# Edge phase: building the destination one-hot on the scalar engine, keeping the lane row in PSUM, and accumulating messages in two banks instead of three

A Trainium2 kernel in raw Bass, reviewed for correctness before it was run.

## The reference

~~~python
import numpy as np
import jax
import jax.numpy as jnp
def _softmax(x, axis=-1):
    return jax.nn.softmax(x, axis=axis)
def _gelu(x):
    return jax.nn.gelu(x, approximate=True)
def _silu(x):
    return jax.nn.silu(x)
def _sigmoid(x):
    return jax.nn.sigmoid(x)
def _layernorm(x, axis=-1, eps=1e-05):
    m = jnp.mean(x, axis=axis, keepdims=True)
    v = jnp.var(x, axis=axis, keepdims=True)
    return (x - m) / jnp.sqrt(v + eps)
def _scatter_add(tgt, idx, src, axis=0):
    return tgt.at[idx].add(src)
def _segment_sum(src, seg, n):
    return jax.ops.segment_sum(src, seg, n)
kernel_name = 'mk_gnn_resnorm_d1_gnn_r8_4b4870'
def setup_inputs(seed: int=0):
    np.random.seed(seed)
    _w = jnp.asarray
    def _rec_inputs():
        import jax
        import jax.numpy as jnp
        _gk = jax.random.key(seed)
        x = -0.0006008 + 1.001 * jax.random.normal(jax.random.fold_in(_gk, 1), (6250, 128), jnp.float32)
        src = jax.random.randint(jax.random.fold_in(_gk, 2), (200000,), 0, 6250, jnp.int32)
        dst = jax.random.randint(jax.random.fold_in(_gk, 3), (200000,), 0, 6250, jnp.int32)
        _o = jnp.argsort(dst, stable=True)
        src = src[_o]
        dst = dst[_o]
        edge_type_32 = jax.random.randint(jax.random.fold_in(_gk, 12), (200000,), 0, 32, jnp.int32)
        node_type_16 = jax.random.randint(jax.random.fold_in(_gk, 13), (6250,), 0, 16, jnp.int32)
        return (x, src, dst, edge_type_32, node_type_16)
    x, src, dst, edge_type_32, node_type_16 = _rec_inputs()
    def _L0_gnn_setup():
        import jax, jax.numpy as jnp
        import numpy as np
        N = 2500
        E = 40000
        DIN = 128
        HID = 128
        H = 8
        HS = HID // H
        NT = 16
        RT = 32
        L = 2
        OUT = 128
        SQRT_D = float(np.sqrt(HS))
        def typed_linear(x, t, W):
            y_all = jnp.einsum('nd,tdo->nto', x, W)
            return jnp.take_along_axis(y_all, t[:, None, None], axis=1)[:, 0]
        def edge_softmax(a, dst, n):
            amax = jax.ops.segment_max(a, dst, num_segments=n)
            ex = jnp.exp(a - amax[dst])
            s = jax.ops.segment_sum(ex, dst, num_segments=n)
            return ex / s[dst]
        def gt_layer(x, ntype, etype, src, dst, Wk, Wq, Wv, Wa, Watt, Wmsg, pri, skip, g, b):
            n = x.shape[0]
            k = typed_linear(x, ntype, Wk).reshape(n, H, HS)
            q = typed_linear(x, ntype, Wq).reshape(n, H, HS)
            v = typed_linear(x, ntype, Wv).reshape(n, H, HS)
            kT = jnp.einsum('nhd,htdo->nhto', k, Watt)
            vT = jnp.einsum('nhd,htdo->nhto', v, Wmsg)
            kw = kT[src, :, etype]
            m = vT[src, :, etype]
            a = jnp.einsum('ehd,ehd->eh', kw, q[dst]) * pri[:, etype].T / SQRT_D
            att = edge_softmax(a, dst, n)
            msg = (m * att[:, :, None]).reshape(-1, H * HS)
            hag = jax.ops.segment_sum(msg, dst, num_segments=n)
            h = jax.nn.silu(typed_linear(hag, ntype, Wa))
            alpha = jax.nn.sigmoid(skip[ntype])[:, None]
            h = h * alpha + x * (1.0 - alpha)
            mu = jnp.mean(h, axis=-1, keepdims=True)
            var = jnp.mean((h - mu) ** 2, axis=-1, keepdims=True)
            return (h - mu) * jax.lax.rsqrt(var + 1e-05) * g + b
        key = jax.random.key(seed)
        ks = jax.random.split(key, 16)
        f32 = jnp.float32
        return {'x': jax.random.normal(ks[0], (N, DIN), f32), 'ntype': jax.random.randint(ks[1], (N,), 0, NT), 'etype': jax.random.randint(ks[2], (E,), 0, RT), 'src': jax.random.randint(ks[3], (E,), 0, N), 'dst': jax.random.randint(ks[4], (E,), 0, N), 'Wk': jax.random.normal(ks[5], (L, NT, DIN, HID), f32) / np.sqrt(DIN), 'Wq': jax.random.normal(ks[6], (L, NT, DIN, HID), f32) / np.sqrt(DIN), 'Wv': jax.random.normal(ks[7], (L, NT, DIN, HID), f32) / np.sqrt(DIN), 'Wa': jax.random.normal(ks[8], (L, NT, HID, HID), f32) / np.sqrt(HID), 'Watt': jax.random.normal(ks[9], (L, H, RT, HS, HS), f32) / np.sqrt(HS), 'Wmsg': jax.random.normal(ks[10], (L, H, RT, HS, HS), f32) / np.sqrt(HS), 'pri': jnp.ones((L, H, RT), f32), 'skip': jnp.ones((L, NT), f32), 'ln_g': jnp.ones((L, HID), f32), 'ln_b': jnp.zeros((L, HID), f32), 'ff_w': jax.random.normal(ks[11], (HID, OUT), f32) / np.sqrt(HID), 'ff_b': jnp.zeros((OUT,), f32)}
    _L0_gnn_all = _L0_gnn_setup()
    _L0_gnn_in = {k: v for k, v in _L0_gnn_all.items() if k in ('Wk', 'Wq', 'Wv', 'Wa', 'Watt', 'Wmsg', 'pri', 'skip', 'ln_g', 'ln_b', 'ff_w', 'ff_b')}
    del _L0_gnn_all
    return {'x': x, 'src': src, 'dst': dst, 'edge_type_32': edge_type_32, 'node_type_16': node_type_16, 'L0_gnn_Wk': _L0_gnn_in['Wk'], 'L0_gnn_Wq': _L0_gnn_in['Wq'], 'L0_gnn_Wv': _L0_gnn_in['Wv'], 'L0_gnn_Wa': _L0_gnn_in['Wa'], 'L0_gnn_Watt': _L0_gnn_in['Watt'], 'L0_gnn_Wmsg': _L0_gnn_in['Wmsg'], 'L0_gnn_pri': _L0_gnn_in['pri'], 'L0_gnn_skip': _L0_gnn_in['skip'], 'L0_gnn_ln_g': _L0_gnn_in['ln_g'], 'L0_gnn_ln_b': _L0_gnn_in['ln_b'], 'L0_gnn_ff_w': _L0_gnn_in['ff_w'], 'L0_gnn_ff_b': _L0_gnn_in['ff_b']}
def reference(x, src, dst, edge_type_32, node_type_16, L0_gnn_Wk, L0_gnn_Wq, L0_gnn_Wv, L0_gnn_Wa, L0_gnn_Watt, L0_gnn_Wmsg, L0_gnn_pri, L0_gnn_skip, L0_gnn_ln_g, L0_gnn_ln_b, L0_gnn_ff_w, L0_gnn_ff_b):
    import jax
    import jax.numpy as jnp
    def _L0_gnn_ref(x, ntype, etype, src, dst, Wk, Wq, Wv, Wa, Watt, Wmsg, pri, skip, ln_g, ln_b, ff_w, ff_b):
        import jax, jax.numpy as jnp
        import numpy as np
        N = 2500
        E = 40000
        DIN = 128
        HID = 128
        H = 8
        HS = HID // H
        NT = 16
        RT = 32
        L = 2
        OUT = 128
        SQRT_D = float(np.sqrt(HS))
        def typed_linear(x, t, W):
            y_all = jnp.einsum('nd,tdo->nto', x, W)
            return jnp.take_along_axis(y_all, t[:, None, None], axis=1)[:, 0]
        def edge_softmax(a, dst, n):
            amax = jax.ops.segment_max(a, dst, num_segments=n)
            ex = jnp.exp(a - amax[dst])
            s = jax.ops.segment_sum(ex, dst, num_segments=n)
            return ex / s[dst]
        def gt_layer(x, ntype, etype, src, dst, Wk, Wq, Wv, Wa, Watt, Wmsg, pri, skip, g, b):
            n = x.shape[0]
            k = typed_linear(x, ntype, Wk).reshape(n, H, HS)
            q = typed_linear(x, ntype, Wq).reshape(n, H, HS)
            v = typed_linear(x, ntype, Wv).reshape(n, H, HS)
            kT = jnp.einsum('nhd,htdo->nhto', k, Watt)
            vT = jnp.einsum('nhd,htdo->nhto', v, Wmsg)
            kw = kT[src, :, etype]
            m = vT[src, :, etype]
            a = jnp.einsum('ehd,ehd->eh', kw, q[dst]) * pri[:, etype].T / SQRT_D
            att = edge_softmax(a, dst, n)
            msg = (m * att[:, :, None]).reshape(-1, H * HS)
            hag = jax.ops.segment_sum(msg, dst, num_segments=n)
            h = jax.nn.silu(typed_linear(hag, ntype, Wa))
            alpha = jax.nn.sigmoid(skip[ntype])[:, None]
            h = h * alpha + x * (1.0 - alpha)
            mu = jnp.mean(h, axis=-1, keepdims=True)
            var = jnp.mean((h - mu) ** 2, axis=-1, keepdims=True)
            return (h - mu) * jax.lax.rsqrt(var + 1e-05) * g + b
        h = x
        for l in range(L):
            h = gt_layer(h, ntype, etype, src, dst, Wk[l], Wq[l], Wv[l], Wa[l], Watt[l], Wmsg[l], pri[l], skip[l], ln_g[l], ln_b[l])
        return h @ ff_w + ff_b
    x = _layernorm(x + _L0_gnn_ref(x, node_type_16, edge_type_32, src, dst, L0_gnn_Wk, L0_gnn_Wq, L0_gnn_Wv, L0_gnn_Wa, L0_gnn_Watt, L0_gnn_Wmsg, L0_gnn_pri, L0_gnn_skip, L0_gnn_ln_g, L0_gnn_ln_b, L0_gnn_ff_w, L0_gnn_ff_b), axis=-1)
    return x
_drawn_inputs = setup_inputs
def setup_inputs(seed=0):
    import zlib
    import numpy as np
    out = dict(_drawn_inputs(seed))
    spreads = {'L0_gnn_pri': (1.0, 0.2),
     'L0_gnn_skip': (1.0, 0.2),
     'L0_gnn_ln_g': (1.0, 0.2),
     'L0_gnn_ln_b': (0.0, 0.1),
     'L0_gnn_ff_b': (0.0, 0.1)}
    factors = {}
    for name, (base, spread) in spreads.items():
        noise = np.random.default_rng([zlib.crc32(name.encode()), seed]).standard_normal(out[name].shape)
        drawn = base * np.exp(spread * noise) if base else spread * noise
        out[name] = jnp.asarray(drawn.astype(out[name].dtype))
    for name, factor in factors.items():
        out[name] = (out[name] * factor).astype(out[name].dtype)
    return out
~~~

## The kernel before

This version passed the check below.

Parts that the change does not touch are left out, as marked.

~~~python
from contextlib import ExitStack
import numpy as np
from dataclasses import dataclass
import concourse.bass as bass
from concourse import mybir
F32 = mybir.dt.float32
BF16 = mybir.dt.bfloat16
I32 = mybir.dt.int32
ALU = mybir.AluOpType
ACT = mybir.ActivationFunctionType
AX = mybir.AxisListType.X
ds = bass.ds
P = 128
N, E, D = 6250, 200000, 128
H, HS, NT, RT, L = 8, 16, 16, 32, 2
NK = -(-N // P)
NPAD = NK * P
LAST = N - (NK - 1) * P
CT = 16
QT = CT // 4
NCH = -(-E // (2 * CT * P)) * 2
ET = NCH * CT
EP = ET * P
EROW = EP // P
FULL = E // EROW
REST = E - FULL * EROW
WHOLE = FULL // 16 * 16
GT = 112
NG = ET // GT
REC = D + H
BS = 64
NB = (N + NT * (BS - 1)) // BS
NS = -(-NB // 2)
NB = 2 * NS
SLOTS = NS * P
ABSENT = 1 << 20
GP = 3
SG = 7
SC = NK // SG * P
XRING = 4
XAHEAD = 16
QRING = 27
EB = 7
NGP = NS // GP
LEAD = 2
XEARLY = 36
QDUMP = NPAD + P
TP = 16
RING = 3
ROWS = 32
UNITS = 8
BANKS = 3
NPC = RT // TP
AHEAD = 3
ONE = 1
BIG = 1.0e30
INF = 8
EPS = 1e-5
EDGES_AT = [min(3 * n, NK) for n in range(NS + 1)]
RANKS_AT = [(EB * b + EB - 1) // 3 + 2 for b in range(NK // EB)]
ROWS_AT = [max(RANKS_AT[-1] + 5 + GP * g // 2, GP * g + GP - 1) for g in range(NGP)]
X_AT = [min(XRING + n + 2 * max(0, min(n - NK // 3 - 1, 6)), NS) for n in range(NS + 1)]
assert NK % SG == 0 and NK % EB == 0 and SG * NT <= P and ET % GT == 0 and FULL == P - 1 and CT * H == P and NS % GP == 0
def program(nc, x, src, dst, etype, ntype, Wk, Wq, Wv, Wa, Watt, Wmsg, pri, skip, ln_g, ln_b, ff_w, ff_b, out):
    whole = ExitStack()
    def dram(name, shape, dt=F32):
        return nc.dram_tensor(name, shape, dt, kind="Internal").ap()
# ... lines 68 to 91 left out
    def sb(stack, name, shape, dt=F32):
        return stack.enter_context(nc.sbuf_tensor(unique(name), shape, dt))
    def ps(stack, name, shape, dt=F32):
        return stack.enter_context(nc.psum_tensor(unique(name), shape, dt))
# ... lines 96 to 121 left out
    def sem(name, scope=None):
        if name not in sems:
            sems[name] = (scope or whole).enter_context(nc.semaphore(name))
# ... lines 125 to 236 left out
    with nc.Block() as block:
# ... lines 238 to 437 left out
        def _(act):
# ... lines 439 to 453 left out
            for g in range(NG):
                act.wait_ge(s_turn, g + 1)
                act.copy(local_c[:, g * GT:(g + 1) * GT], turn_ps[:, g % 2, 0:GT])
                act.copy(row_c[:, g * GT:(g + 1) * GT], turn_ps[:, g % 2, GT:2 * GT]).then_inc(s_turned, 1)
            act.wait_ge(s_info, 16 * NK)
            act.dma_start(sorted_info[:], info_d.rearrange("(k p) f -> p k f", p=P)).then_inc(s_back, 16)
# ... lines 460 to 462 left out
        def _(pe):
            pe.wait_ge(s_sort, 5)
            pe.matmul(off_ps[0:SG * NT, 0:1], earlier[0:SG * NT, 0:SG * NT], seen[:, SC - 1:SC], start=True, stop=True)
            pe.matmul(off_ps[0:NT, 1:2], same[0:SG * NT, 0:NT], seen[:, SC - 1:SC], start=True, stop=True).then_inc(s_sortp, 1)
            pe.wait_ge(s_sort, 8)
            pe.matmul(off_ps[0:SG * NT, 2:3], t_lane[0:NT, 0:SG * NT], off[0:NT, 2:3], start=True, stop=True).then_inc(s_sortp, 1)
            pe.wait_ge(s_dve, 1)
            pe.transpose(col_ps[:, NK:2 * NK], type_n[:], ident[0:NK, 0:NK])
            pe.wait_ge(s_sort, 10)
            pe.wait_ge(s_back, 1)
            for j in range(SC // P):
                pe.matmul(pos_ps[:, j * SG:(j + 1) * SG], seen[:, j * P:(j + 1) * P], seg[0:SG * NT, :], start=True, stop=True)
            pe.matmul(block_ps[0:1, 0:NB], ones[0:NT - 1, 0:1], passed[0:NT - 1, :], start=True, stop=True).then_inc(s_sortp, 1)
            pe.wait_ge(s_rank, 4)
            pe.matmul(rank_ps[:, 0:1], before[:], off[:, 3:4], start=True, stop=True).then_inc(s_rankp, 1)
            pe.wait_ge(s_dve, 2)
            pe.wait_ge(s_load2, 64)
# ... lines 480 to 489 left out
            pe.wait_ge(s_dve, 9)
            pe.matmul(rank_ps[0:NK, 1:2], before[0:NK, 0:NK], scan_g[:, P - 1:P], start=True, stop=True).then_inc(s_pe, 1)
            pe.wait_ge(s_dve, 10)
            pe.transpose(col_ps[:, 0:NK], tile_n[:], ident[0:NK, 0:NK]).then_inc(s_pe, 1)
# ... lines 494 to 514 left out
    class Update:
# ... lines 516 to 540 left out
        def gather(self, pool, k):
# ... lines 542 to 546 left out
            pool.indirect_dma_start(out=self.agg[:, g % self.ring, j, :], out_offset=None, in_=part_d,
                                    in_offset=bass.IndirectOffsetOnAxis(ap=part_i[:, k:k + 1], axis=0),
                                    bounds_check=EP - 1, oob_is_err=False).then_inc(self.s_agg[g % self.ring], 16)
        def normalise(self, dve, g):
            ks = slice(g * GP, (g + 1) * GP)
            r = g % self.ring
            dve.wait_ge(self.s_agg[r], 16 * GP * (g // self.ring + 1))
            dve.tensor_scalar(self.inv[:, g % 2], self.agg[:, r, :, D:REC], 1e-30, None, ALU.max).then_inc(self.s_inv, 1)
            dve.wait_ge(self.s_inv, 3 * g + 1)
            dve.reciprocal(self.inv[:, g % 2], self.inv[:, g % 2]).then_inc(self.s_inv, 1)
            dve.wait_ge(self.s_inv, 3 * g + 2)
            dve.tensor_tensor(self.inv[:, g % 2], self.inv[:, g % 2], busy_c[:, ks].unsqueeze(2).broadcast_to([P, GP, H]), ALU.mult).then_inc(self.s_inv, 1)
            dve.wait_ge(self.s_inv, 3 * g + 3)
            if g >= 2:
                dve.wait_ge(self.s_tra, g - 1)
            dve.tensor_tensor(self.hag[:, g % 2].rearrange("p k (h d) -> p k h d", h=H),
                              self.agg[:, r, :, 0:D].rearrange("p k (h d) -> p k h d", h=H),
                              self.inv[:, g % 2].unsqueeze(3).broadcast_to([P, GP, H, HS]), ALU.mult).then_inc(self.s_norm, 1)
        def turn(self, pe, g):
            pe.wait_ge(self.s_norm, g + 1)
            if g >= 1:
                pe.wait_ge(self.s_gate if self.shared else self.s_hag_t, g)
            for j in range(GP):
                last = pe.transpose(self.tra_ps[:, j, :], self.hag[:, g % 2, j, :], ident[:])
# ... lines 571 to 586 left out
        def squash(self, act, g):
            act.wait_ge(self.s_pa, g + 1)
            if g >= 2:
                act.wait_ge(self.s_gate, g - 1)
            act.activation(self.tanh[:, g % 2], self.lin_ps[:, g % self.banks, 0:GP, :], ACT.Tanh, scale=0.5).then_inc(self.s_tanh, 1)
        def gate(self, dve, g):
            dve.wait_ge(self.s_tanh, g + 1)
# ... lines 594 to 619 left out
        def norm(self, act, g):
# ... lines 621 to 625 left out
            last.then_inc(self.s_normed, 1)
        def scale(self, dve, g):
            ks = slice(g * GP, (g + 1) * GP)
            gain, bias = (self.nd.scale[:, i, :].unsqueeze(1).broadcast_to([P, GP, D]) for i in range(2))
            dve.wait_ge(self.s_normed, g + 1)
            dve.tensor_tensor(h_sb[:, ks], h_sb[:, ks], gain, ALU.mult).then_inc(self.s_scaled, 1)
            dve.wait_ge(self.s_scaled, g + 1)
            dve.tensor_tensor(h_sb[:, ks], h_sb[:, ks], bias, ALU.add).then_inc(self.s_done, 1)
    prep_sems = set(sems)
    clear([name for name in sems if name not in keep])
    prep.close()
    nd = None
    for l in range(L):
# ... lines 639 to 658 left out
        with nc.Block() as block:
# ... lines 660 to 683 left out
            def _(pool):
# ... lines 685 to 689 left out
                def scatter_kept_q(g):
# ... lines 691 to 694 left out
                    for n in range(g * GP, (g + 1) * GP):
                        pool.indirect_dma_start(out=q_d, out_offset=bass.IndirectOffsetOnAxis(ap=qrow_i[:, n:n + 1], axis=0),
                                                in_=q_keep[:, n % QRING, :], in_offset=None, bounds_check=QDUMP + NPAD - 1,
                                                oob_is_err=False).then_inc(s_q[g % 3], 16)
                def gather_edges(k):
                    b, j = divmod(k, EB)
# ... lines 701 to 704 left out
                def gather_nodes(g):
# ... lines 706 to 710 left out
                    for k in range(g * GP, (g + 1) * GP):
                        pool.indirect_dma_start(out=node_info[:, k, :], out_offset=None, in_=node_d,
                                                in_offset=bass.IndirectOffsetOnAxis(ap=node_i[:, k:k + 1], axis=0),
                                                bounds_check=NPAD - 1, oob_is_err=False).then_inc(s_inf[g % 2], 16)
                def beside(n):
                    for k in range(EDGES_AT[n], EDGES_AT[n + 1]):
# ... lines 717 to 726 left out
                for n in range(NS):
# ... lines 728 to 732 left out
                    for c in range(NPC):
# ... lines 734 to 736 left out
                        pool.indirect_dma_start(out=piece_rows,
                                                out_offset=bass.IndirectOffsetOnAxis(ap=piece_i[:, n, c:c + 1], axis=0),
                                                in_=piece[:, m % RING].rearrange("p t f -> p (t f)"), in_offset=None,
                                                bounds_check=N * NPC - 1, oob_is_err=False).then_inc(s_piece[m % RING], 16)
                        if c == 0 and not l:
                            beside(n)
# ... lines 743 to 746 left out
                for r in range(3):
                    pool.wait_ge(s_q[r], q_landed[r] + 16 * len(range(r, NS, 3)) if l else 48 * len(range(r, NGP, 3)))
            def turn_h(pe, n):
                if up:
# ... lines 751 to 756 left out
            def copy_h(act, n):
# ... lines 758 to 760 left out
                else:
                    act.wait_ge(s_zero, 1)
                act.copy(blocks(h_t[:, n % 2, :]), node_ps[:, 0, :].rearrange("p (b c) -> p b c", c=BS)).then_inc(s_ht, 1)
            def multiply_h(pe, n, types):
                pe.wait_ge(s_ht, n + 1)
# ... lines 766 to 768 left out
            def copy_qkv(act, n):
# ... lines 770 to 772 left out
                if l:
                    if n >= 3:
                        act.wait_ge(s_q[n % 3], q_landed[n % 3] + 16 * (n // 3))
                    act.copy(qkv_s[:, n % 3, :], node_ps[:, 1:4, :].rearrange("p a c -> p (a c)")).then_inc(s_qkvc, 1)
                else:
                    if n >= QRING:
                        g = (n - QRING) // GP
                        act.wait_ge(s_q[g % 3], 48 * (g // 3 + 1))
                    act.copy(q_keep[:, n % QRING, :], node_ps[:, 1, :])
                    act.copy(qkv_s[:, n % 3, D:3 * D], node_ps[:, 2:4, :].rearrange("p a c -> p (a c)")).then_inc(s_qkvc, 1)
            def turn_kv(pe, n):
                pe.wait_ge(s_qkvc, n + 1)
# ... lines 785 to 787 left out
            def copy_kv(act, n):
                act.wait_ge(s_kvt, n + 1)
                if n >= 2:
                    act.wait_ge(s_k, (n - 1) * UNITS)
                    act.wait_ge(s_v, (n - 1) * UNITS)
                act.copy(kv_t[:, n % 2], node_ps[:, 0:2, :]).then_inc(s_kvc, 1)
            @block.tensor
            def _(pe):
# ... lines 796 to 806 left out
                for n in range(NS):
                    ahead, j = n // GP + LEAD, n % GP
                    pe.wait_ge(s_kvc, n + 1)
                    for u in range(UNITS // 2):
# ... lines 811 to 826 left out
                        for i in (2 * u, 2 * u + 1):
                            for a, (bank, s, s_copied) in enumerate(((k_ps, s_k, s_kc), (v_ps, s_v, s_vc))):
# ... lines 829 to 832 left out
                                pe.matmul(bank[:, f % BANKS, :], kv_t[rows, n % 2, a, :],
                                          edge_w[rows, a, ts, :].rearrange("p t o -> p (t o)"),
                                          start=True, stop=True).then_inc(s, 1)
            def fill(eng, copy, a, n, i, bank, s, s_copied):
                rows, ts = unit(a, i)
                m = n * NPC + i // (UNITS // NPC)
# ... lines 839 to 957 left out
        def gather_last(pool, g):
            pool.indirect_dma_start(out=part_l[:, g, :], out_offset=None, in_=part_d,
                                    in_offset=bass.IndirectOffsetOnAxis(ap=last_i[0:GT, g:g + 1], axis=0)).then_inc(s_last, 16)
        st = ExitStack()
        row_s = sb(st, "row_s", [P, 2, CT], I32)
        kv_e = sb(st, "kv_e", [P, 2, CT, 2 * D])
        q_w = sb(st, "q_w", [P, 2, CT, D])
        local_b = sb(st, "local_b", [P, 2, CT * P], BF16)
        flag = sb(st, "flag", [CT, 2, 2, P])
        of_rank = sb(st, "of_rank", [P, 2, CT, P])
        to_rank = sb(st, "to_rank", [P, 2, CT, P])
        kq = sb(st, "kq", [P, CT, D])
        score = sb(st, "score", [P, P])
        score_t = sb(st, "score_t", [P, P])
        run_max = sb(st, "run_max", [P, P])
        rank_max = sb(st, "rank_max", [P, P])
        below = sb(st, "below", [P, P])
        prob_t = sb(st, "prob_t", [P, P])
        ends_max = sb(st, "ends_max", [P, 2, 2])
        pv = sb(st, "pv", [P, 2, CT, REC])
        sums = sb(st, "sums", [P, 2, CT, REC])
        UB = 3
        batches = [(a, min(a + UB, CT)) for a in range(0, CT, UB)]
        qe_ps = ps(st, "qe_ps", [P, CT * D])
        turn_ps = ps(st, "turn_ps", [P, 4, P])
        sum_ps = ps(st, "sum_ps", [P, 3, 512])
        with nc.Block() as block:
            two = lambda n: [sem(f"e_{n}{b}") for b in range(2)]
            (s_idx, s_q, s_loc, s_flag, s_of, s_to, s_qe, s_kq, s_score, s_turn, s_turned, s_scan, s_below, s_exp,
             s_prob, s_pcol, s_used, s_ends, s_endsd, s_out, s_go) = (two(n) for n in (
                 "idx", "q", "loc", "flag", "of", "to", "qe", "kq", "score", "turn", "turned", "scan", "below",
                 "exp", "prob", "pcol", "used", "ends", "endsd", "out", "go"))
            s_win = sem("e_win")
            if not l:
                s_blank, s_filled = sem("e_blank"), sem("e_filled")
            s_kv = [[sem(f"e_kv{b}{q}") for q in range(4)] for b in range(2)]
            s_pv = [[sem(f"e_pv{b}{q}") for q in range(4)] for b in range(2)]
            s_sum = [sem(f"e_sum{k}") for k in range(3)]
            s_sumc = [sem(f"e_sumc{k}") for k in range(3)]
            fwd_d = start_d[0:EP].rearrange("(c t e) -> c t e", t=CT, e=P)
            rev_d = start_d[1:EP + 1].rearrange("(c t e) -> c t e", t=CT, e=P)
            loc_d = local_d.rearrange("(c a n) -> c a n", a=1, n=CT * P)
            out_d = part_d.rearrange("(j c t) f -> c j t f", t=CT, j=P)
            ends_d = max_d.rearrange("(c p) k -> c p k", p=P)
            @block.gpsimd
            def _(pool):
                for s in (*s_turn, *s_used, *s_endsd, *s_out, *s_sumc, *(s for quarters in s_pv for s in quarters)):
                    pool.sem_inc(s, ONE)
                with pool.Fori(0, NCH // 2) as i:
                    for b in range(2):
                        pool.wait_ge(s_idx[b], i + 1)
                        pool.sem_inc(s_go[0], 1)
                        for t in range(CT):
                            if t % QT == 0:
                                pool.wait_ge(s_pv[b][t // QT], ONE + i)
                                if t == AHEAD * QT:
                                    pool.wait_ge(s_pv[1 - b][0], ONE + i + b)
                                pool.sem_inc(s_go[0], 1)
                            pool.indirect_dma_start(out=kv_e[:, b, t, :], out_offset=None, in_=table_d,
                                                    in_offset=bass.IndirectOffsetOnAxis(ap=row_s[:, b, t:t + 1], axis=0)
                                                    ).then_inc(s_kv[b][t // QT], 16)
                early = (NG - 1) * GT // CT
                for b in range(2):
                    pool.wait_ge(s_out[b], ONE + 16 * len(range(b, early, 2)))
                for g in range(NG - 1):
                    gather_last(pool, g)
            def kvs(eng, b, q, i):
                eng.wait_ge(s_kv[b][q], l * (NCH // 2 * 16 * QT) + (i + 1) * 16 * QT)
            def load_ranks(sp, c, b, i, first=False):
                if not first:
                    sp.wait_ge(s_qe[b], i * 4)
                sp.dma_start(local_b[:, b, :], loc_d[ds(c, 1), 0, :].broadcast_to([P, CT * P])).then_inc(s_loc[b], 16)
                slow = sp.value_load(slow_r[0:1, ds(c, 1)], min_val=0, max_val=1)
                with sp.If(slow == 0):
                    r = sp.value_load(first_r[0:1, ds(c * CT, 1)], min_val=0, max_val=NPAD)
                    sp.dma_start(q_w[:, b, 0, :], q_d[ds(r, P), :]).then_inc(s_q[b], 16)
                with sp.Else():
                    for t in range(CT):
                        r = sp.value_load(first_r[0:1, ds(c * CT + t, 1)], min_val=0, max_val=NPAD)
                        sp.dma_start(q_w[:, b, t, :], q_d[ds(r, P), :]).then_inc(s_win, 16)
                    sp.wait_ge(s_win, 16 * CT)
                    sp.sem_clear(s_win)
                    sp.sem_inc(s_q[b], 16)
            @block.sync
            def _(sp):
                for b in range(2):
                    load_ranks(sp, b, b, 0, first=True)
                with sp.Fori(0, NCH // 2) as i:
                    for b in range(2):
                        c = i * 2 + b
                        sp.wait_ge(s_turn[b], ONE + i)
                        sp.sem_inc(s_go[1], 1)
                        for d, rows in ((0, fwd_d), (1, rev_d)):
                            sp.dma_start(flag[:, b, d, :], rows[ds(c, 1), :, :].rearrange("a t e -> t (a e)")).then_inc(s_flag[b], 16)
                        load_ranks(sp, c + 2, b, i + 1)
                for b in range(2):
                    sp.wait_ge(s_q[b], (NCH // 2 + 1) * 16)
            def spread_ranks(dve, c, b, i):
                dve.wait_ge(s_loc[b], (i + 1) * 16)
                for q in range(4):
                    dve.tensor_scalar(of_rank[:, b, q * QT:(q + 1) * QT, :].rearrange("p t e -> p (t e)"),
                                      local_b[:, b, q * QT * P:(q + 1) * QT * P], part[:], None, ALU.is_equal).then_inc(s_of[b], 1)
            def place_edges(dve, c, b, i, q):
                dve.wait_ge(s_used[b], ONE + i)
                dve.tensor_tensor(to_rank[:, b, q * QT:(q + 1) * QT], lane[:].unsqueeze(1).broadcast_to([P, QT, P]),
                                  local_c[:, ds(c * CT + q * QT, QT)].unsqueeze(2).broadcast_to([P, QT, P]), ALU.is_equal
                                  ).then_inc(s_to[b], 1)
            @block.vector
            def _(dve):
                if not l:
                    dve.memset(sums[:, 1], 0.0).then_inc(s_blank, 1)
                for b in range(2):
                    spread_ranks(dve, b, b, 0)
                for q in range(4):
                    place_edges(dve, 0, 0, 0, q)
                with dve.Fori(0, NCH // 2) as i:
                    for b in range(2):
                        c = i * 2 + b
                        for q in range(4):
                            ts = slice(q * QT, (q + 1) * QT)
                            dve.wait_ge(s_qe[b], i * 4 + q + 1)
                            kvs(dve, b, q, i)
                            dve.tensor_tensor(kq[:, ts], kv_e[:, b, ts, 0:D], qe_ps[:, q * QT * D:(q + 1) * QT * D].rearrange(
                                "p (t f) -> p t f", t=QT), ALU.mult).then_inc(s_kq[b], 1)
                            dve.wait_ge(s_kq[b], i * 4 + q + 1)
                            dve.tensor_reduce(score[:, q * QT * H:(q + 1) * QT * H], kq[:, ts].rearrange("p t (h d) -> p (t h) d", h=H),
                                              AX, ALU.add).then_inc(s_score[b], 1)
                            if q in (1, 2):
                                place_edges(dve, c + 1, 1 - b, i + b, 2 * q - 2)
                                place_edges(dve, c + 1, 1 - b, i + b, 2 * q - 1)
                        dve.wait_ge(s_turned[b], i + 1)
                        dve.tensor_tensor_scan(run_max[:], turn_ps[:, 1, :], score_t[:], -BIG, ALU.add, ALU.max).then_inc(s_scan[b], 1)
                        dve.wait_ge(s_scan[b], i * 2 + 1)
                        dve.tensor_tensor_scan(rank_max[:, ::-1], turn_ps[:, 2, ::-1], run_max[:, ::-1], -BIG, ALU.add, ALU.max
                                               ).then_inc(s_scan[b], 1)
                        dve.wait_ge(s_scan[b], i * 2 + 2)
                        dve.tensor_tensor(below[:], score_t[:], rank_max[:], ALU.subtract).then_inc(s_below[b], 1)
                        spread_ranks(dve, c + 2, b, i + 1)
                        dve.wait_ge(s_pcol[b], i + 1)
                        for q in range(4):
                            ts = slice(q * QT, (q + 1) * QT)
                            prob = turn_ps[:, 3, q * QT * H:(q + 1) * QT * H].rearrange("p (t h) -> p t h", t=QT)
                            dve.tensor_tensor(pv[:, b, ts, 0:D].rearrange("p t (h d) -> p t h d", h=H),
                                              kv_e[:, b, ts, D:2 * D].rearrange("p t (h d) -> p t h d", h=H),
                                              prob.unsqueeze(3).broadcast_to([P, QT, H, HS]),
                                              ALU.mult).then_inc(s_pv[b][q], 1)
            @block.scalar
            def _(act):
                for b in range(2):
                    act.copy(row_s[:, b, :], row_c[:, b * CT:(b + 1) * CT]).then_inc(s_idx[b], 1)
                if not l:
                    act.wait_ge(s_blank, 1)
                    for c in range((NG - 1) * GT // CT, NCH):
                        act.dma_start(out_d[c:c + 1, :, :, :].rearrange("a j t f -> j (a t) f"), sums[:, 1]).then_inc(s_filled, 16)
                    act.wait_ge(s_filled, 16 * (NCH - (NG - 1) * GT // CT))
                with act.Fori(0, NCH // 2) as i:
                    for b in range(2):
                        c = i * 2 + b
                        for q in range(4):
                            kvs(act, b, q, i)
                        act.copy(row_s[:, b, :], row_c[:, ds((c + 2) * CT, CT)]).then_inc(s_idx[b], 1)
                        act.wait_ge(s_turn[b], ONE + i + 1)
                        act.copy(score_t[:], turn_ps[:, 0, :]).then_inc(s_turned[b], 1)
                        act.wait_ge(s_below[b], i + 1)
                        act.activation(prob_t[:], below[:], ACT.Exp).then_inc(s_exp[b], 1)
                        act.wait_ge(s_endsd[b], ONE + i * 16)
                        act.copy(ends_max[:, b, :], rank_max[:, 0:P:P - 1]).then_inc(s_ends[b], 1)
                        act.wait_ge(s_ends[b], i + 1)
                        act.dma_start(ends_d[ds(c, 1), :, :].rearrange("a p k -> p (a k)"), ends_max[:, b, :]).then_inc(s_endsd[b], 16)
                        act.wait_ge(s_prob[b], i + 1)
                        act.wait_ge(s_used[b], ONE + i)
                        act.copy(pv[:, b, :, D:REC], turn_ps[:, 3, :].rearrange("p (t h) -> p t h", t=CT)).then_inc(s_pcol[b], 1)
                        act.wait_ge(s_out[b], ONE + i * 16)
                        for n, (t0, t1) in enumerate(batches):
                            if n == len(batches) - 1:
                                act.wait_ge(s_used[b], ONE + i + 1)
                            elif n % 3 == 2:
                                act.wait_ge(s_sum[2], c + 1)
                            else:
                                act.wait_ge(s_sum[n % 3], c * 2 + n // 3 + 1)
                            last = act.copy(sums[:, b, t0:t1, :], sum_ps[:, n % 3, 0:(t1 - t0) * REC].rearrange("p (t f) -> p t f", f=REC)
                                            ).then_inc(s_sumc[n % 3], 1)
                        for k in range(3):
                            act.wait_ge(s_sumc[k], ONE + c * 2 + 2)
                        act.dma_start(out_d[ds(c, 1), :, :, :].rearrange("a j t f -> j (a t) f"), sums[:, b]).then_inc(s_out[b], 16)
                for b in range(2):
                    act.wait_ge(s_out[b], ONE + NCH // 2 * 16)
                    act.wait_ge(s_endsd[b], ONE + NCH // 2 * 16)
            def spread_q(pe, slow, b, q, i):
                for t in range(q * QT, (q + 1) * QT):
                    rows = q_w[:, b, 0, :] if t == 0 else q_w[:, b, ds(slow * t, 1), :].rearrange("p a f -> p (a f)")
                    last = pe.matmul(qe_ps[:, t * D:(t + 1) * D], of_rank[:, b, t, :], rows, start=True, stop=True)
                last.then_inc(s_qe[b], 1)
            @block.tensor
            def _(pe):
                slow = pe.value_load(slow_r[0:1, 0:1], min_val=0, max_val=1)
                pe.wait_ge(s_q[0], 16)
                pe.wait_ge(s_of[0], 4)
                for q in range(4):
                    spread_q(pe, slow, 0, q, 0)
                with pe.Fori(0, NCH // 2) as i:
                    for b in range(2):
                        c = i * 2 + b
                        slow = pe.value_load(slow_r[0:1, ds(c + 1, 1)], min_val=0, max_val=1)
                        pe.wait_ge(s_q[1 - b], (i + b + 1) * 16)
                        pe.wait_ge(s_of[1 - b], (i + b + 1) * 4)
                        for q in range(3):
                            pe.wait_ge(s_kq[b], i * 4 + q + 1)
                            spread_q(pe, slow, 1 - b, q, i + b)
                        pe.wait_ge(s_score[b], (i + 1) * 4)
                        pe.transpose(turn_ps[:, 0, :], score[:], ident[:])
                        pe.wait_ge(s_flag[b], (i + 1) * 32)
                        for d in range(2):
                            last = pe.matmul(turn_ps[:, 1 + d, :], spread[:], flag[:, b, d, :], start=True, stop=True)
                        last.then_inc(s_turn[b], 1)
                        spread_q(pe, slow, 1 - b, 3, i + b)
                        pe.wait_ge(s_exp[b], i + 1)
                        pe.transpose(turn_ps[:, 3, :], prob_t[:], ident[:]).then_inc(s_prob[b], 1)
                        pe.wait_ge(s_to[b], (i + 1) * 4)
                        pe.wait_ge(s_pcol[b], i + 1)
                        for n, (t0, t1) in enumerate(batches):
                            pe.wait_ge(s_pv[b][(t1 - 1) // QT], ONE + i + 1)
                            pe.wait_ge(s_sumc[n % 3], ONE + c * 2 + n // 3)
                            for t in range(t0, t1):
                                last = pe.matmul(sum_ps[:, n % 3, (t - t0) * REC:(t - t0 + 1) * REC], to_rank[:, b, t, :],
                                                 pv[:, b, t, :], start=True, stop=True)
                            last.then_inc(s_sum[n % 3] if n < len(batches) - 1 else s_used[b], 1)
        st.close()
        lay = ExitStack()
        w_buf = sb(lay, "w_buf", [P, SLOTS])
        nd = node_tiles(lay)
        st = ExitStack()
        part_f = sb(st, "part_f", [GT, NG, REC])
        part_m = sb(st, "part_m", [GT, NG, 2 * H])
        wide = w_buf[0:GT, 0:NG * 4 * D].rearrange("t (g j d) -> t g j d", g=NG, j=4)
        hot = sb(st, "hot", [P, NS, NT])
        cont_b = sb(st, "cont_b", [P, ET])
        through = sb(st, "through", [P, ET])
        into = sb(st, "into", [P, ET])
        turned = [sb(st, "tile_" + n, [P, ET]) for n in ("fo", "lo", "fs", "ls", "fm", "lm")]
        fo, lo, fs, ls, fm, lm = turned
        max_t = sb(st, "max_t", [P, ET + 1])
        out_t = sb(st, "out_t", [P, ET + 1])
        sum_t = sb(st, "sum_t", [P, ET + 1])
        tile_ps = ps(st, "tile_ps", [P, 2, 2, 512])
        back_ps = ps(st, "back_ps", [P, 2, 512])
        with nc.Block() as block:
            s_load, s_wide, s_turn, s_copy, s_v, s_exp, s_back, s_rec, s_out, s_w, s_skip, s_gate, s_x, s_zero = (
# ... lines 1206 to 1217 left out
            def _(sp):
                sp.dma_start(nd.skip[:], skip[l:l + 1, :].broadcast_to([P, NT])).then_inc(s_skip, 16)
                sp.dma_start(part_f[:], first_rows).then_inc(s_load, 16)
                sp.dma_start(part_m[:], max_d.rearrange("(g t h) k -> t g (h k)", t=GT, h=H)).then_inc(s_load, 16)
                for tile, array in ((cont_b, cont_d), (through, single_d)):
                    sp.dma_start(tile[:], array.rearrange("(a n) -> a n", a=1).broadcast_to([P, ET])).then_inc(s_load, 16)
                sp.dma_start(nd.w_a[:], Wa[l].rearrange("t i o -> i t o")).then_inc(s_w, 16)
                for i, rows in enumerate((ln_g, ln_b)):
                    sp.dma_start(nd.scale[:, i, :], rows[l:l + 1, :].broadcast_to([P, D])).then_inc(s_w, 16)
                if l < L - 1:
                    sp.wait_ge(s_copy, NG)
                    load_w(sp, w_qkv_of(w_buf), l + 1, s_w)
                sp.wait_ge(s_rec, NG)
                sp.dma_start(first_rows, part_f[:]).then_inc(s_out, 16)
                sp.wait_ge(s_w, 16 * (6 if l < L - 1 else 3))
                sp.wait_ge(s_out, 16)
            @block.tensor
# ... lines 1235 to 1250 left out
            def _(act):
                act.wait_ge(s_skip, 16)
                act.activation(nd.skip[:], nd.skip[:], ACT.Exp, scale=-1.0).then_inc(s_gate, 1)
                for g in range(NG):
                    act.wait_ge(s_turn, g + 1)
# ... lines 1256 to 1262 left out
            def _(dve):
# ... lines 1264 to 1271 left out
                dve.wait_ge(s_gate, 3)
                dve.tensor_tensor(hot[:], hot[:], nd.skip[:].unsqueeze(1).broadcast_to([P, NS, NT]), ALU.mult).then_inc(s_gate, 1)
                dve.wait_ge(s_gate, 4)
                dve.tensor_reduce(nd.alpha[:], hot[:], AX, ALU.add).then_inc(s_gate, 1)
# ... lines 1276 to 1327 left out
                for g in range(NG):
                    dve.wait_ge(s_back, g + 1)
                    dve.tensor_copy(part_f[:, g, 0:D], back_ps[0:GT, g % 2, 0:D])
                    dve.tensor_copy(part_f[:, g, D:REC], back_ps[0:GT, g % 2, D:2 * D:HS]).then_inc(s_rec, 1)
        st.close()
        clear([name for name in sems if name not in prep_sems | keep])
# ... lines 1334 to 1345 left out
    with nc.Block() as block:
# ... lines 1347 to 1350 left out
        def _(sp):
            sp.dma_start(w_f[:], ff_w).then_inc(s_w, 16)
            sp.dma_start(b_f[:], ff_b.rearrange("(a d) -> a d", a=1).broadcast_to([P, D])).then_inc(s_w, 16)
            sp.wait_ge(s_w, 32)
        @block.gpsimd
        def _(pool):
            def store(g):
                pool.wait_ge(s_normed, g + 1)
                for k in range(g * GP, (g + 1) * GP):
                    pool.indirect_dma_start(out=out, out_offset=bass.IndirectOffsetOnAxis(ap=node_i[:, k:k + 1], axis=0),
                                            in_=x_s[:, k, :], in_offset=None, bounds_check=N - 1, oob_is_err=False).then_inc(s_out, 16)
            for i in range(NGP + 8):
                if i < NGP:
# ... lines 1364 to 1372 left out
        def _(pe):
# ... lines 1374 to 1380 left out
            def multiply_h(g):
                pe.wait_ge(s_ht, g + 1)
                if g >= 2:
                    pe.wait_ge(s_sum, 2 * (g - 1) - 1)
                for j in range(GP):
                    last = pe.matmul(y_ps[:, g % 2, j, :], h_t[:, g % 2, j, :], w_f[:], start=True, stop=True)
# ... lines 1387 to 1408 left out
        def _(act):
            def copy_h(g):
                act.wait_ge(s_trh, g + 1)
                if g >= 2:
                    act.wait_ge(s_y, g - 1)
                act.copy(h_t[:, g % 2], trh_ps[:, 0:GP, :]).then_inc(s_ht, 1)
            def root(g):
                act.wait_ge(s_var, g + 1)
# ... lines 1417 to 1440 left out
        def _(dve):
            def sums(g):
                ks = slice(g * GP, (g + 1) * GP)
                dve.wait_ge(s_y, g + 1)
                if g * GP + GP > XEARLY:
                    dve.wait_ge(s_x, 16 * NS)
                dve.tensor_tensor(x_s[:, ks], y_ps[:, g % 2, 0:GP, :], x_s[:, ks], ALU.add).then_inc(s_sum, 1)
                dve.wait_ge(s_sum, 2 * g + 1)
                dve.tensor_tensor(x_s[:, ks], x_s[:, ks], b_f[:].unsqueeze(1).broadcast_to([P, GP, D]), ALU.add).then_inc(s_sum, 1)
                dve.wait_ge(s_sum, 2 * g + 2)
                for j in range(GP):
                    last = dve.bn_stats(stats[:, j, :], x_s[:, g * GP + j, :])
# ... lines 1453 to 1485 left out
_INS = ["x", "src", "dst", "edge_type_32", "node_type_16", "L0_gnn_Wk", "L0_gnn_Wq", "L0_gnn_Wv", "L0_gnn_Wa", "L0_gnn_Watt",
        "L0_gnn_Wmsg", "L0_gnn_pri", "L0_gnn_skip", "L0_gnn_ln_g", "L0_gnn_ln_b", "L0_gnn_ff_w", "L0_gnn_ff_b"]
def kernel(**inputs):
# ... lines 1489 to 1492 left out
    for name in _INS:
        a = np.ascontiguousarray(inputs[name])
        arrays[f"in_{name}"] = a
        args.append(nc.dram_tensor(f"in_{name}", a.shape, mybir.dt.from_np(a.dtype), kind="ExternalInput").ap())
    out = nc.dram_tensor("out_0", (N, D), F32, kind="ExternalOutput").ap()
# ... lines 1498 to 1501 left out
~~~

## The change

The change takes work and port contention off the vector engine in the edge loop. The `of_rank` one-hot is now built on the scalar engine as `Relu(1 - |part - local|)`, in two passes over four quarters. The lane row that `place_edges` compares against is copied once into a PSUM bank, so that comparison has only one SBUF input and need not contend with GpSimd's SBUF reads. The bank for it comes from `sum_ps`, which shrinks from three banks to two, with the batch counts rewritten in terms of `SB` and `PER`.

~~~diff
--- before.py
+++ after.py
@@ -975,26 +975,31 @@
         prob_t = sb(st, "prob_t", [P, P])
         ends_max = sb(st, "ends_max", [P, 2, 2])
         pv = sb(st, "pv", [P, 2, CT, REC])
         sums = sb(st, "sums", [P, 2, CT, REC])
-        UB = 3
+        UB, SB = 3, 2
         batches = [(a, min(a + UB, CT)) for a in range(0, CT, UB)]
+        PER = len(batches) // SB
+        assert len(batches) % SB == 0
         qe_ps = ps(st, "qe_ps", [P, CT * D])
         turn_ps = ps(st, "turn_ps", [P, 4, P])
-        sum_ps = ps(st, "sum_ps", [P, 3, 512])
+        sum_ps = ps(st, "sum_ps", [P, SB, 512])
+        fixed_ps = ps(st, "fixed_ps", [P, 512])
+        lane_ps = fixed_ps[:, 0:P]
         with nc.Block() as block:
             two = lambda n: [sem(f"e_{n}{b}") for b in range(2)]
             (s_idx, s_q, s_loc, s_flag, s_of, s_to, s_qe, s_kq, s_score, s_turn, s_turned, s_scan, s_below, s_exp,
              s_prob, s_pcol, s_used, s_ends, s_endsd, s_out, s_go) = (two(n) for n in (
                  "idx", "q", "loc", "flag", "of", "to", "qe", "kq", "score", "turn", "turned", "scan", "below",
                  "exp", "prob", "pcol", "used", "ends", "endsd", "out", "go"))
-            s_win = sem("e_win")
+            s_win, s_fixed = sem("e_win"), sem("e_fixed")
+            s_apart = two("apart")
             if not l:
                 s_blank, s_filled = sem("e_blank"), sem("e_filled")
             s_kv = [[sem(f"e_kv{b}{q}") for q in range(4)] for b in range(2)]
             s_pv = [[sem(f"e_pv{b}{q}") for q in range(4)] for b in range(2)]
-            s_sum = [sem(f"e_sum{k}") for k in range(3)]
-            s_sumc = [sem(f"e_sumc{k}") for k in range(3)]
+            s_sum = [sem(f"e_sum{k}") for k in range(SB)]
+            s_sumc = [sem(f"e_sumc{k}") for k in range(SB)]
             fwd_d = start_d[0:EP].rearrange("(c t e) -> c t e", t=CT, e=P)
             rev_d = start_d[1:EP + 1].rearrange("(c t e) -> c t e", t=CT, e=P)
             loc_d = local_d.rearrange("(c a n) -> c a n", a=1, n=CT * P)
             out_d = part_d.rearrange("(j c t) f -> c j t f", t=CT, j=P)
@@ -1051,24 +1056,31 @@
                             sp.dma_start(flag[:, b, d, :], rows[ds(c, 1), :, :].rearrange("a t e -> t (a e)")).then_inc(s_flag[b], 16)
                         load_ranks(sp, c + 2, b, i + 1)
                 for b in range(2):
                     sp.wait_ge(s_q[b], (NCH // 2 + 1) * 16)
-            def spread_ranks(dve, c, b, i):
-                dve.wait_ge(s_loc[b], (i + 1) * 16)
+            def spread_ranks(act, c, b, i, first=False):
+                act.wait_ge(s_loc[b], (i + 1) * 16)
+                if not first:
+                    act.wait_ge(s_qe[b], i * 4)
                 for q in range(4):
-                    dve.tensor_scalar(of_rank[:, b, q * QT:(q + 1) * QT, :].rearrange("p t e -> p (t e)"),
-                                      local_b[:, b, q * QT * P:(q + 1) * QT * P], part[:], None, ALU.is_equal).then_inc(s_of[b], 1)
+                    rows = of_rank[:, b, q * QT:(q + 1) * QT, :].rearrange("p t e -> p (t e)")
+                    act.activation(rows, local_b[:, b, q * QT * P:(q + 1) * QT * P], ACT.Abs, scale=-1.0, bias=part[:, 0:1]
+                                   ).then_inc(s_apart[b], 1)
+                for q in range(4):
+                    rows = of_rank[:, b, q * QT:(q + 1) * QT, :].rearrange("p t e -> p (t e)")
+                    act.wait_ge(s_apart[b], i * 4 + q + 1)
+                    act.activation(rows, rows, ACT.Relu, scale=-1.0, bias=ones[:, 0:1]).then_inc(s_of[b], 1)
             def place_edges(dve, c, b, i, q):
                 dve.wait_ge(s_used[b], ONE + i)
-                dve.tensor_tensor(to_rank[:, b, q * QT:(q + 1) * QT], lane[:].unsqueeze(1).broadcast_to([P, QT, P]),
+                dve.tensor_tensor(to_rank[:, b, q * QT:(q + 1) * QT], lane_ps.unsqueeze(1).broadcast_to([P, QT, P]),
                                   local_c[:, ds(c * CT + q * QT, QT)].unsqueeze(2).broadcast_to([P, QT, P]), ALU.is_equal
                                   ).then_inc(s_to[b], 1)
             @block.vector
             def _(dve):
                 if not l:
                     dve.memset(sums[:, 1], 0.0).then_inc(s_blank, 1)
-                for b in range(2):
-                    spread_ranks(dve, b, b, 0)
+                dve.tensor_copy(lane_ps, lane[:]).then_inc(s_fixed, 1)
+                dve.wait_ge(s_fixed, 1)
                 for q in range(4):
                     place_edges(dve, 0, 0, 0, q)
                 with dve.Fori(0, NCH // 2) as i:
                     for b in range(2):
@@ -1091,9 +1103,8 @@
                         dve.tensor_tensor_scan(rank_max[:, ::-1], turn_ps[:, 2, ::-1], run_max[:, ::-1], -BIG, ALU.add, ALU.max
                                                ).then_inc(s_scan[b], 1)
                         dve.wait_ge(s_scan[b], i * 2 + 2)
                         dve.tensor_tensor(below[:], score_t[:], rank_max[:], ALU.subtract).then_inc(s_below[b], 1)
-                        spread_ranks(dve, c + 2, b, i + 1)
                         dve.wait_ge(s_pcol[b], i + 1)
                         for q in range(4):
                             ts = slice(q * QT, (q + 1) * QT)
                             prob = turn_ps[:, 3, q * QT * H:(q + 1) * QT * H].rearrange("p (t h) -> p t h", t=QT)
@@ -1109,8 +1120,10 @@
                     act.wait_ge(s_blank, 1)
                     for c in range((NG - 1) * GT // CT, NCH):
                         act.dma_start(out_d[c:c + 1, :, :, :].rearrange("a j t f -> j (a t) f"), sums[:, 1]).then_inc(s_filled, 16)
                     act.wait_ge(s_filled, 16 * (NCH - (NG - 1) * GT // CT))
+                for b in range(2):
+                    spread_ranks(act, b, b, 0, first=True)
                 with act.Fori(0, NCH // 2) as i:
                     for b in range(2):
                         c = i * 2 + b
                         for q in range(4):
@@ -1130,17 +1143,18 @@
                         act.wait_ge(s_out[b], ONE + i * 16)
                         for n, (t0, t1) in enumerate(batches):
                             if n == len(batches) - 1:
                                 act.wait_ge(s_used[b], ONE + i + 1)
-                            elif n % 3 == 2:
-                                act.wait_ge(s_sum[2], c + 1)
+                            elif n % SB == SB - 1:
+                                act.wait_ge(s_sum[SB - 1], c * (PER - 1) + n // SB + 1)
                             else:
-                                act.wait_ge(s_sum[n % 3], c * 2 + n // 3 + 1)
-                            last = act.copy(sums[:, b, t0:t1, :], sum_ps[:, n % 3, 0:(t1 - t0) * REC].rearrange("p (t f) -> p t f", f=REC)
-                                            ).then_inc(s_sumc[n % 3], 1)
-                        for k in range(3):
-                            act.wait_ge(s_sumc[k], ONE + c * 2 + 2)
+                                act.wait_ge(s_sum[n % SB], c * PER + n // SB + 1)
+                            last = act.copy(sums[:, b, t0:t1, :], sum_ps[:, n % SB, 0:(t1 - t0) * REC].rearrange("p (t f) -> p t f", f=REC)
+                                            ).then_inc(s_sumc[n % SB], 1)
+                        for k in range(SB):
+                            act.wait_ge(s_sumc[k], ONE + c * PER + PER)
                         act.dma_start(out_d[ds(c, 1), :, :, :].rearrange("a j t f -> j (a t) f"), sums[:, b]).then_inc(s_out[b], 16)
+                        spread_ranks(act, c + 2, b, i + 1)
                 for b in range(2):
                     act.wait_ge(s_out[b], ONE + NCH // 2 * 16)
                     act.wait_ge(s_endsd[b], ONE + NCH // 2 * 16)
             def spread_q(pe, slow, b, q, i):
@@ -1176,13 +1190,13 @@
                         pe.wait_ge(s_to[b], (i + 1) * 4)
                         pe.wait_ge(s_pcol[b], i + 1)
                         for n, (t0, t1) in enumerate(batches):
                             pe.wait_ge(s_pv[b][(t1 - 1) // QT], ONE + i + 1)
-                            pe.wait_ge(s_sumc[n % 3], ONE + c * 2 + n // 3)
+                            pe.wait_ge(s_sumc[n % SB], ONE + c * PER + n // SB)
                             for t in range(t0, t1):
-                                last = pe.matmul(sum_ps[:, n % 3, (t - t0) * REC:(t - t0 + 1) * REC], to_rank[:, b, t, :],
+                                last = pe.matmul(sum_ps[:, n % SB, (t - t0) * REC:(t - t0 + 1) * REC], to_rank[:, b, t, :],
                                                  pv[:, b, t, :], start=True, stop=True)
-                            last.then_inc(s_sum[n % 3] if n < len(batches) - 1 else s_used[b], 1)
+                            last.then_inc(s_sum[n % SB] if n < len(batches) - 1 else s_used[b], 1)
         st.close()
         lay = ExitStack()
         w_buf = sb(lay, "w_buf", [P, SLOTS])
         nd = node_tiles(lay)
~~~

## The check

The check is the build for the chip, then a run in the instruction-level simulator with its race detector on. The run must end, and the outputs must be finite and agree with the reference within bounds. The ways it can end:

A. it passes
B. a data race: two accesses to the same memory (SBUF, PSUM or DRAM) that nothing orders, a PSUM bank conflict among them
C. a semaphore race: a wait that different increments can meet, or an increment or clear that is not ordered with a wait and can change what the wait sees
D. deadlock or hang: instructions wait on each other for ever, whether the build finds the cycle, the simulator stops, or the run times out
E. NaN or inf turns up in an output or on the way
F. wrong values: finite, but they differ from the reference by more than the check allows
G. a read of memory that was never written or still holds another tile's data, or an access out of bounds
H. the build refuses the kernel: no space, an operand or instruction that the hardware rules do not allow, or a check of the builder such as low-precision accumulation
I. the chip stops the program with an error

## The review, before the run

**PSUM space.** `qe_ps` takes 4 banks, `turn_ps` 1, `sum_ps` 2 and `fixed_ps` 1, which is exactly 8. Only the vector engine touches `fixed_ps`. The copy is followed by `dve.wait_ge(s_fixed, 1)` before the first `place_edges`. That comparison has one PSUM operand and one SBUF operand, which the Trainium skill (PSUM page) allows.

**Two-bank ring.** `CT=16, UB=3` gives six batches, so `PER=3`.
- Bank 0 holds n=0,2,4, and all three increment `s_sum[0]`. ACT waits for `c*3+1`, `c*3+2` and `c*3+3`.
- Bank 1 holds n=1,3,5. Only n=1,3 increment `s_sum[1]`, so the waits `c*2+1` and `c*2+2` are right. Batch 5 goes through `s_used[b]`.
- Each bank gets three `s_sumc` increments per chunk, on top of Pool's initial `ONE`. PE waits `ONE + c*3 + n//2`, which covers every earlier copy out of that bank, including batch 5 of the previous chunk. The closing wait `ONE + c*PER + PER` matches.
- Three records are 408 floats, under 512.

**`of_rank[b]`, rewritten two chunks later.** On the vector engine the reuse was covered by its own earlier `s_qe` waits. ACT has none, so the change adds `act.wait_ge(s_qe[b], i * 4)`. Called with `i+1`, it needs `(i+1)*4`, meaning all four `spread_q` of chunk c are done. PE reads are therefore ordered before the Abs pass. Relu in place waits `s_apart[b] >= i*4+q+1`, with four increments per call from one engine.

**`local_b[b]`.** SP reloads it after `s_qe[b] >= (i+1)*4`. The chain is Abs, `s_apart`, Relu, `s_of`, PE, `s_qe`, SP, so the reload cannot overtake the read.

**Deadlock.** PE in chunk c needs `s_of` for chunk c+1, which ACT produces at the end of chunk c-1. ACT there needs `s_loc` from SP and `s_qe` for chunk c-1, both earlier. The pre-loop calls supply chunks 0 and 1.

At the last trip, `s_loc` reaches 50*16 = 800 against a wait of `(48+2)*16`. PE's last `s_of[0]` wait is 200, and 4+49*4 = 200 is posted by the end of chunk 96. There is no cycle.

**Tail of the block.** The final Relu for chunk 99 is waited on by nobody. It is a compute instruction, so its ordering rests on the end-of-block synchronisation before `st.close()` and `clear`. The edge loop's DMAs are still awaited explicitly, including the last `local_b` loads.

**Semaphores over layers.** `e_fixed` and `e_apart*` are new names, so the layer-end `clear` resets them unless `keep` lists them. The net cost is one extra semaphore.

**Removed vector work.** `score_t`, `rank_max`, `turn_ps` and `pv` are still ordered by `s_turned`, `s_below`, `s_pcol` and `s_used`. None relied on `spread_ranks`.

**Numerics.** Ranks are integers, so `|part - local|` is 0 or at least 1, and Relu gives exactly 1 or 0. Rounded large bf16 values still give 0. The Trainium skill (ScalarE page) lists Abs and Relu in the same table set as Exp.

**Least trust: two things decided outside the visible code.**
- `ones[:, 0:1]` is now read after `prep.close()`, while its only other visible use is the prep matmul `ones[0:NT - 1, 0:1]`. If `ones` lived in `prep`, the bias would be another tile's bytes. `lane` and `part` were already used this late; `ones` is not shown to be.
- Chunks 98 and 99 read the tail of `local_d`. If it is not initialised, a NaN could turn up on the way. The same tail chunks also index `first_r` and `slow_r` through bounded `value_load`, and `local_c` and `row_c` past `ET`. That suggests the padding is initialised.

Neither shows a positive sign of being wrong, and every count that can be worked out closes.

A 0.72, B 0.04, C 0.02, D 0.03, E 0.06, F 0.04, G 0.05, H 0.03, I 0.01

Forecast: A

## The result

The version passed the check. It also gave the right result on a Trainium2 chip.

## Which parts matter

Each of these was run through the same check:

- the change without its part at lines 1134 to 1184 (from `elif n % 3 == 2:`) of the kernel before: was refused by the build ("IndexError: list index out of range /   line 1511, in kernel: program(nc, *args, out) /   line 1115, in program: @block.scalar")

## Why

The version holds because its new sharing is counted in numbers that close, and each producer runs early enough for its consumer.

**Two-bank message ring.** Six batches over two banks give `PER = 3`. PE refills a bank only after `pe.wait_ge(s_sumc[n % SB], ONE + c * PER + n // SB)`. For `n` = 2 in chunk 0 that is 2, the initial `ONE` plus the copy of batch 0. For `n` = 1 in a later chunk it is 1 + 3c, which includes the copy of the previous chunk's batch 5.

In the other direction the two banks count differently. Batches 0, 2 and 4 all raise `s_sum[0]`, while batch 5 raises `s_used[b]` instead of `s_sum[1]`. So bank 1 waits `c * (PER - 1) + n // SB + 1`.

With `c * PER` there, chunk 1 would hang (not run). ACT's wait before copying batch 1 would ask for 4. Only 3 would be posted, two from chunk 0 and one from batch 1. The fourth comes from batch 3, later in PE's order, and batch 3 waits for the copy of batch 1.

The one run with a part left out bears on this ring. With the old `n % 3` lines kept on ACT and PE, and without the `spread_ranks` call at the end of a chunk, which lies in the same part, the build stopped with "IndexError: list index out of range", as `s_sum` then has two entries and `n % 3 == 2` asks for the third. It shows that allocation and indexing must move together. It does not test the counts.

**`of_rank` and `local_b` on ACT.** At the end of chunk c, ACT overwrites `of_rank[:, b]`, which PE read for chunk c. `act.wait_ge(s_qe[b], i * 4)`, called with `i + 1`, asks for all four spreads of chunk c. The same order also follows from `s_loc`: in `load_ranks` SP waits on `s_qe[b]` before it starts the load that ACT waits for. Dropping the explicit wait alone would therefore leave a chain through SP; whether the race detector follows that chain was not run.

The reload of `local_b` is held back by Abs, `s_apart`, Relu, `s_of`, PE and `s_qe`.

**In-place second pass.** Relu reads what Abs wrote, ordered by `act.wait_ge(s_apart[b], i * 4 + q + 1)`. Without it no semaphore would order the two passes, only their place in one engine's program (not run).

**No cycle.** PE in chunk c needs `s_of` for chunk c+1. ACT posts it before the loop or at the end of chunk c-1. Across 49 trips `s_loc[b]` reaches 800, and the last wait asks for 800.

**Lane row in PSUM.** `fixed_ps` is a bank's width of its own. It is written once in each layer and read only by the vector engine, after `dve.wait_ge(s_fixed, 1)`. The four allocations use 4 + 1 + 2 + 1 = 8 banks.

**Values.** `Relu(1 - |part - local|)` is exactly 1 when the integers agree and 0 otherwise, so the one-hot is the same as with `is_equal`.

**Not settled.** The allocation of `ones` and the padding of `local_d` are in lines left out. The pass fits both being sound, but no run isolates either. No run isolates any of the new waits.

## On a chip

The run on a Trainium2 chip gave the right result, so correctness on the chip is shown for this run. Nothing printed says whether the simulator follows the loading of activation tables: the Trainium skill's ScalarE page says a function missing from the active set writes wrong values without a fault, and that the compiler back end normally prevents this by placing a load. Whether moving work off the vector engine makes the kernel faster rests on nothing shown.

## The review in hindsight

The forecast was right. The step that decided it was counting each bank separately: noticing that only n=1,3 increment `s_sum[1]` and that batch 5 goes through `s_used[b]`, so that `c * (PER - 1)` is the correct term. The order of producers and the `s_of` and `s_loc` totals at the last trip then spoke against a hang.

Two points were left less sharp than the printed code allows. The review treated the added `s_qe` wait as the guard that replaces the vector engine's own waits. `load_ranks` already waits on `s_qe[b]` before the load behind `s_loc`, so the order was doubly covered.

The worry about NaN in the tail of `local_d` could also be narrowed. PE spreads chunk 98 into `qe_ps`, but the vector engine's last chunk is 97, so that product is never read. The one-hot of chunk 99 is never used by PE at all. A NaN there could arise on the way but could not reach an output. The doubt about `ones` could not be closed from the lines printed.

## What to carry to other kernels

When a ring of PSUM banks changes size, recount every semaphore per bank, especially where one batch signals through a different semaphore, and work out the second chunk with numbers. Keep the allocation, the list lengths and every modulus in one constant: here the old modulus with the new list length was refused by the build. When work moves to another engine, list the waits that the old engine made earlier in its own stream and find what supplies each on the new one, either a wait or a chain through another engine.
